# A change to a kernel

A Trainium2 kernel in raw Bass. Each change is traced through the code before it is run; then its result is given, and at the end why.

## The inputs

From the reference program:

~~~python
kernel_name = 'mk_seq_postln_d1_jaxref_r4_b59cee'
_drawn_inputs = setup_inputs
def setup_inputs(seed: int=0):
    np.random.seed(seed)
    _w = jnp.asarray
    def _L0_attn_setup():
        import jax, jax.numpy as jnp
        import numpy as np
        IN_FEATURES = 512
        HEAD_NUM = 64
        D = IN_FEATURES // HEAD_NUM
        SCALE = float(np.sqrt(D))
        key = jax.random.key(seed)
        ks = jax.random.split(key, 9)
        F = IN_FEATURES
        x = jax.random.normal(ks[0], (4, 256, F), dtype=jnp.float32)
        w = lambda k: jax.random.normal(k, (F, F), dtype=jnp.float32) * 0.02
        b = lambda k: jax.random.normal(k, (F,), dtype=jnp.float32) * 0.01
        return {'x': x, 'Wq': w(ks[1]), 'bq': b(ks[2]), 'Wk': w(ks[3]), 'bk': b(ks[4]), 'Wv': w(ks[5]), 'bv': b(ks[6]), 'Wo': w(ks[7]), 'bo': b(ks[8])}
    _L0_attn_in = _L0_attn_setup()
    def _L0_ffn_setup():
        import jax, jax.numpy as jnp
        import numpy as np
        TOPK = 6
        CAP = 256
        ROUTE_SCALE = 1.0
        key = jax.random.key(seed)
        k = jax.random.split(key, 6)
        B, T, C = (2, 512, 512)
        E, H, HS = (64, 64, 128)
        std = 0.01
        return {'x': jax.random.normal(k[0], (B, T, C), jnp.float32), 'w_gate': jax.random.normal(k[1], (C, E), jnp.float32) * std, 'w_shared_up': jax.random.normal(k[2], (C, 2 * HS), jnp.float32) * std, 'w_shared_down': jax.random.normal(k[3], (HS, C), jnp.float32) * std, 'w_up': jax.random.normal(k[4], (E, C, 2 * H), jnp.float32) * std, 'w_down': jax.random.normal(k[5], (E, H, C), jnp.float32) * std}
    _L0_ffn_in = _L0_ffn_setup()
    _d = {'L0_attn_x': _L0_attn_in['x'], 'L0_attn_Wq': _L0_attn_in['Wq'], 'L0_attn_bq': _L0_attn_in['bq'], 'L0_attn_Wk': _L0_attn_in['Wk'], 'L0_attn_bk': _L0_attn_in['bk'], 'L0_attn_Wv': _L0_attn_in['Wv'], 'L0_attn_bv': _L0_attn_in['bv'], 'L0_attn_Wo': _L0_attn_in['Wo'], 'L0_attn_bo': _L0_attn_in['bo'], 'L0_ffn_w_gate': _L0_ffn_in['w_gate'], 'L0_ffn_w_shared_up': _L0_ffn_in['w_shared_up'], 'L0_ffn_w_shared_down': _L0_ffn_in['w_shared_down'], 'L0_ffn_w_up': _L0_ffn_in['w_up'], 'L0_ffn_w_down': _L0_ffn_in['w_down']}
    _x0 = _d['L0_attn_x']
    _d['L0_attn_x'] = jax.random.normal(jax.random.fold_in(jax.random.key(seed), 1), (1, 2048, 512), dtype=_x0.dtype)
    del _x0
    return _d
def setup_inputs(seed=0):
    import zlib
    import numpy as np
    out = dict(_drawn_inputs(seed))
    spreads = {}
    factors = {'L0_attn_Wq': 8.0,
     'L0_attn_bq': 8.0,
     'L0_attn_Wk': 8.0,
     'L0_attn_bk': 8.0,
     'L0_attn_Wv': 7.693,
     'L0_attn_bv': 8.0,
     'L0_attn_Wo': 6.288,
     'L0_attn_bo': 5.907,
     'L0_ffn_w_gate': 8.0,
     'L0_ffn_w_shared_up': 8.0,
     'L0_ffn_w_shared_down': 8.0,
     'L0_ffn_w_up': 8.0,
     'L0_ffn_w_down': 8.0}
    for name, (base, spread) in spreads.items():
        noise = np.random.default_rng([zlib.crc32(name.encode()), seed]).standard_normal(out[name].shape)
        drawn = base * np.exp(spread * noise) if base else spread * noise
        out[name] = jnp.asarray(drawn.astype(out[name].dtype))
    for name, factor in factors.items():
        out[name] = (out[name] * factor).astype(out[name].dtype)
    return out
~~~

## The kernel

This version passes the check below. Parts that the changes do not touch are left out, as marked.

~~~python
from contextlib import ExitStack
import numpy as np
import concourse.bass as bass
from concourse import mybir
F32 = mybir.dt.float32
F32R = mybir.dt.float32r
BF16 = mybir.dt.bfloat16
U32 = mybir.dt.uint32
ALU = mybir.AluOpType
ACT = mybir.ActivationFunctionType
AX = mybir.AxisListType
P = 128
BANK = 512
# ... lines 14 to 24 left out
def build(nc, x, x_t, Wq, bq, Wk, bk, Wv, bv, Wo, bo, w_gate, w_sup, w_sdown, w_up, w_down, out):
    _, T, C = x.shape
    D = 64
    H = C // D
    SCALE = float(np.sqrt(8.0))
    E = w_gate.shape[2]
# ... lines 31 to 33 left out
    TOPK, CAP, EPS = 6, 256, 1e-5
    NT = T // P
    QC = 256
    QT = QC // P
    NCH = T // QC
# ... lines 39 to 41 left out
    WITH = C + TOPK
# ... lines 43 to 45 left out
    with ctx:
        def sb(name, shape, dt=F32, stack=ctx):
            return stack.enter_context(nc.sbuf_tensor(name, shape, dt))
        def sem(name):
            return ctx.enter_context(nc.semaphore(name))
        def hbm(name, shape, dt=F32):
            return nc.dram_tensor(name, shape, dt).ap()
        q_hbm = hbm("q_hbm", (H // 2, 2, P, T))
        x1_hbm = hbm("x1_hbm", (T, C))
# ... lines 55 to 60 stand in the diff
        ident = sb("ident", [P, P])
        code_row = sb("code_row", [P, NT, TOPK])
        zeros = sb("zeros", [P, ZW])
        weight_of = sb("weight_of", [P, NT, TOPK])
        half_neg = sb("half_neg", [P, 1])
        code_of = sb("code_of", [P, E], U32)
        att = ExitStack()
# ... lines 68 to 72 left out
        k_stack = sb("k_stack", [P, H, T], F32R, att)
        early = ExitStack()
        w_raw = [None] + [sb(f"w_raw{i}", [P, KC, C], F32, early) for i in (1, 2)]
        raw_k = ExitStack()
        w_raw[0] = sb("w_raw0", [P, KC, C], F32, raw_k)
# ... lines 78 to 80 left out
        q_hi.append(sb("q_hi1", [P, 2 * BANK], F32R, early))
# ... lines 82 to 87 left out
        bo_all = sb("bo_all", [P, C], F32, att)
        before = sb("before", [P, P], BF16, att)
        ones_bf = sb("ones_bf", [P, P], BF16, att)
        iota_e = sb("iota_e", [P, E], F32, att)
        count_so_far = sb("count_so_far", [P, E], BF16, att)
        row_min = sb("row_min", [P, 2, QT, 2], F32, att)
        row_sum = sb("row_sum", [P, 2, QT, 2], F32, att)
        row_inv = sb("row_inv", [P, QT], F32, att)
# ... lines 96 to 98 left out
        w_hi[0], w_lo[0] = (sb(name, [P, KC, C], F32R, pro) for name in ("w_hi0", "w_lo0"))
        v_rows = ExitStack()
        v_gap = sb("v_gap", [P, 2, C], F32, v_rows)
        v_plain = [sb(f"v_plain{i}", [P, 2, C], F32, v_rows) for i in range(2)]
        v_rows.close()
        w_hi[1], w_lo[1] = (sb(name, [P, KC, C], F32R, pro) for name in ("w_hi1", "w_lo1"))
        bias_k = sb("bias_k", [P, KC], F32, pro)
        bias_q = sb("bias_q", [P, KC], F32, pro)
        pro.close()
        prob = sb("prob", [P, 2, QT, T], F32, att)
# ... lines 109 to 114 stand in the diff
        resid = [sb(f"resid{i}", [P, WITH], F32, att) for i in range(QT)]
        x1_t = sb("x1_t", [P, KC, P], F32, att)
        moments = sb("moments", [P, 18], F32, att)
        stats = (moments[:, 0:6], moments[:, 6:12])
        mean_var, rstd = (moments[:, 12:14], moments[:, 14:16]), (moments[:, 16:17], moments[:, 17:18])
        class Routing:
            def __init__(self, name):
                small = sb(f"small{name}", [P, 1 + 4 * TOPK], F32, att)
# ... lines 123 to 125 left out
                self.score = sb(f"score{name}", [P, E], F32, att)
                self.top = sb(f"top{name}", [P, 8], F32, att)
                self.top_i = sb(f"top_i{name}", [P, 8], U32, att)
                self.picked = sb(f"picked{name}", [P, E], BF16, att)
            def over_turned(self, x1_t):
                self.x1_t = x1_t
                self.onehot = x1_t[:, 0:TOPK * E // P, :].rearrange("p a b -> p (a b)").rearrange(
                    "p (k e) -> p k e", e=E)
# ... lines 134 to 160 left out
        y_out = [sb(f"y_out{i}", [P, 2, C], F32, moe) for i in range(NY)]
        up_hi = [sb(f"up_hi{i}", [P, KC, 2 * HE], F32R, moe) for i in range(NU)]
        up_lo = [sb(f"up_lo{i}", [P, KC, 2 * HE], F32R, moe) for i in range(NU)]
        row_at = sb("row_at", [P, 2 * E], U32, moe)
        hit = [sb(f"hit{i}", [P, 2, 2, TOPK], U32, moe) for i in range(2)]
        NP, ND = 13 + DEFER, 6
        rows_hi.append(sb("rows_hi2", [P, KC, CAP], F32R, moe))
        rows_lo.append(sb("rows_lo2", [P, KC, CAP], F32R, moe))
        up_pairs += [sb(f"up_pair{i}", [P, 2, KC, 2 * HE], F32, moe) for i in range(NB // 2, 11)]
        down_w += [sb(f"down_w{i}", [2 * HE, C], F32, moe) for i in range(NB // 2, ND)]
        up_pairs += [sb(f"up_pair{i}", [P, 2, KC, 2 * HE], F32, moe) for i in range(11, 13)]
        moe.close()
        rows_hi.append(rows_behind[0])
        rows_lo.append(rows_behind[1])
        LATE_ROWS = (0, 1, 3)
        NG, BY_PE = 7, 3
        got = [sb(f"got{i}", [P, TOPK, C]) for i in range(NG)]
        f_stats = hid[0][:, 0:12].rearrange("p (t n) -> p t n", t=2)
        f_mv = hid[0][:, 12:12 + 2 * NT].rearrange("p (t n) -> p t n", n=2)
        f_rstd, f_shift = (hid[0][:, 44 + i * NT:44 + (i + 1) * NT] for i in range(2))
        g_const, g_lo, g_vlo, g_join, g_bias, g_root, g_count = (sem(f"pool_{n}") for n in (
# ... lines 182 to 192 stand in the diff
            "x_lo", "w_lo", "k_lo", "q_lo", "v_add", "v_lo"))
        v_min, v_lo, v_sum, v_inv, v_scaled = (sem(f"dve_{n}") for n in ("min", "p_lo", "sum", "inverse", "scaled"))
        v_resid, v_norm = sem("dve_resid"), sem("dve_norm")
        v_meas, v_route = [sem(f"dve_measure{j}") for j in range(2)], [sem(f"dve_route{j}") for j in range(2)]
        v_suplo, v_rlo, v_gate, v_hid, v_base = (sem(f"dve_{n}") for n in (
            "sup_lo", "rows_lo", "gate", "hid", "base"))
        v_acc, v_fin, a_out = sem("dve_acc"), sem("dve_final"), sem("act_out")
        a_diag, p_comb, v_rowat, v_code = sem("act_diag"), sem("pe_combined"), sem("dve_row_at"), sem("dve_code")
        d_x = [sem(f"dma_x{i}") for i in range(KC + 3)]
        d_w = [sem(f"dma_w{i}") for i in range(KC + 2)]
        d_bias, d_bv, d_once, d_wo, d_zero, d_sup = (sem(f"dma_{n}") for n in (
# ... lines 204 to 209 stand in the diff
        NI = SH + E
        for d in range(DEFER):
            unused = base[:, 2 * (SH - 1 + d):2 * (SH + d), :].rearrange("p t n -> p (t n)")
            up_pairs.append(unused.rearrange("p (g k h) -> p g k h", g=2, k=KC))
        d_r, d_up = [sem(f"dma_rows{b}") for b in range(NB)], [sem(f"dma_up{b}") for b in range(NP)]
        d_down = [sem(f"dma_down{b}") for b in range(ND)]
        d_yzero, d_fill = sem("dma_y_zero"), sem("dma_zero_block")
        d_y = [sem(f"dma_y{b}") for b in range(NY)]
        d_got = [sem(f"dma_got{i}") for i in range(NG)]
        d_last = [sem(f"dma_got_last{i}") for i in range(3)]
        d_o, v_last = sem("dma_out"), sem("dve_last")
        STEPS, LAG = 4, 6
        LAST = NCH * H * STEPS
        NS = NT // 2
# ... lines 224 to 250 left out
        def wait_bank(e, take, bank):
# ... lines 252 to 264 left out
            elif kind == "turn" and n % 2:
                e.wait_ge(a_copy, n // 2 + 1)
# ... lines 267 to 272 left out
            elif n < SH or n >= NI:
                e.wait_ge(v_base, n + 1 if n < SH else n - E + 1)
# ... lines 275 to 310 left out
        y_pieces = y_hbm.rearrange("(g p t) n -> g p (t n)", p=P, t=2)
        NZ, Z_EARLY = T * TOPK // (2 * P), 39
# ... lines 313 to 315 left out
        def prologue_over(e):
            e.wait_ge(p_v, NS)
            e.wait_ge(v_vlo, NS)
            e.wait_ge(g_vlo, NS)
            e.wait_ge(a_vhi, 2 * NS)
# ... lines 321 to 327 left out
        def attention_over(e):
            e.wait_ge(p_scores, LAST)
            e.wait_ge(p_pv, LAST)
        def head_out(e, m):
            if m % 2:
                e.wait_ge(d_feats, 16 * (m // 2 + 1))
            else:
                e.wait_ge(g_join, m + 1)
        def keys_under_rows(n):
            return (2 * (n + 1) * WITH - 1) // T
        def head_used(e, h):
            e.wait_ge(p_scores, (END * H + h) * STEPS + STEPS)
# ... lines 340 to 369 left out
        def load_rows(e, n):
# ... lines 371 to 376 left out
            elif n >= SH:
                rows_free(e, b, n - SH)
                if n < SH + NB:
                    for j in range(2):
                        e.wait_ge(d_scat[j], 16 * TOPK * NCH)
                e.dma_start(rows[b][:, :, :], disp_rows[n - SH]).then_inc(d_r[b], 16)
            else:
                head_used(e, keys_under_rows(n))
                e.wait_ge(d_st, 16 * (NT - 4))
                e.dma_start(rows[b][:, :, 0:C], x1_rows[n]).then_inc(d_r[b], 16)
        def up_w(g):
            return up_pairs[g // 2 % NP][:, g % 2, :, :]
        def load_up(e, pair):
# ... lines 390 to 394 left out
            elif pair >= NB // 2:
# ... lines 396 to 398 left out
                if 11 <= pair < 13:
                    e.wait_ge(p_proj, 2 * NCH)
# ... lines 401 to 404 left out
                if pair == 12:
                    for j in range(2):
                        e.wait_ge(v_route[j], K_ROUTE * NCH)
# ... lines 408 to 421 left out
        LAST_TILE, BESIDE, PIECES = NT - 1, NT - 4, 3
# ... lines 423 to 439 left out
        def sync(e):
# ... lines 441 to 455 left out
            e.dma_start(bv_all, bv.partition_broadcast(P)).then_inc(d_bv, 16)
            load_w(KC + 1)
            e.dma_start(wg_sb[:, :, :], w_gate[:, :, :]).then_inc(d_once, 16)
            e.dma_start(bo_all[:, :], bo.partition_broadcast(P)).then_inc(d_once, 16)
            e.wait_ge(g_const, 5)
            def zero_disp(pieces):
                for g in pieces:
                    e.dma_start(disp_pieces[g], zero_hbm).then_inc(d_zero, 16)
# ... lines 464 to 475 left out
            def load_q(m):
                c, h = divmod(m, H)
                if m >= 2:
                    e.wait_ge(p_scores, 4 * (m - 2) + 4)
# ... lines 480 to 488 left out
            def store_x1(t, j):
                e.wait_ge(v_norm, t + 1)
                e.dma_start(x1_hbm[t * P:(t + 1) * P, :], resid[j][:, 0:C]).then_inc(
# ... lines 492 to 499 left out
            def load_resid(c, j):
                if c == END:
                    head_used(e, keys_under_rows(NS - 1))
                elif c:
                    e.wait_ge(d_scat[j], 16 * TOPK * c)
                    e.wait_ge(d_st, 16 * 2 * c)
                e.dma_start(rows_of_chunk(c, j), x_tiles[c * QT + j]).then_inc(d_resid[j], 16)
            def load_for_shared(s):
# ... lines 508 to 510 left out
                elif s == 23:
                    for j in range(QT):
                        load_resid(END, j)
                elif s == 24:
                    head_used(e, 4)
                    e.dma_start(sup_w[:, :, :], w_sup[:, :, :]).then_inc(d_sup, 16)
                    e.dma_start(sdown_w[:, :], w_sdown).then_inc(d_sup, 16)
# ... lines 518 to 525 stand in the diff
                mv, uv = divmod(s - LAG - 1, STEPS)
                if mv >= 0 and uv == STEPS - 1:
                    e.wait_ge(v_scaled, mv + 1)
                    e.dma_start(moved[0:D, :], scaled[D:P, :]).then_inc(d_moved, 16)
                    if mv % H == H - 1 and mv // H < END:
                        jobs.append(chunk_end(mv // H))
                mj, uj = divmod(s - LAG - 2, STEPS)
                if mj >= 0 and uj == STEPS - 1 and mj % 2:
                    e.wait_ge(g_join, mj + 1)
                    e.dma_start(feats[D:P, (mj % H) // 2, :], moved[0:D, :]).then_inc(d_feats, 16)
                if s >= 30 and (s - 30) % 32 == 0 and (s - 30) // 32 < END:
                    load_resid((s - 30) // 32, 0)
                if s >= 40 and (s - 40) % 32 == 0:
                    load_resid((s - 40) // 32, 1)
                load_for_shared(s - END * H * STEPS)
# ... lines 541 to 550 stand in the diff
            for pair in range(NB // 2, NP):
                if pair != 12:
                    load_up(e, pair)
            for pair in range(NB // 2, ND):
                load_down(e, pair)
# ... lines 556 to 560 left out
            for n in range(SH - 2, NI):
# ... lines 562 to 564 left out
                for pair in range(ups, min(E // 2, (n + 2 * NP - SH + 4) // 2)):
# ... lines 566 to 568 left out
                if (n - SH) % 2 == 0 and ND <= pair < E // 2:
# ... lines 570 to 572 left out
            e.wait_ge(d_yzero, 16 * NZ)
            for b in range(NY):
                e.wait_ge(d_y[b], 32 * (E // NY))
# ... lines 576 to 587 left out
        def gpsimd(e):
            e.memset(ident[:, :], 0.0).then_inc(g_const, 1)
# ... lines 590 to 603 left out
            for g in range(NS):
                e.wait_ge(a_vhi, 2 * g + 2)
                src = v_plain[g % 2][:, 0, :].rearrange("p (h c) -> p h c", h=H)
                e.tensor_tensor(v_pair[:, 2 * g, :, D:P], src, v_pair[:, 2 * g, :, 0:D].bitcast(F32),
                                ALU.subtract).then_inc(g_vlo, 1)
# ... lines 609 to 620 left out
            def scatter(c, j, k):
                if k == 0:
                    e.wait_ge(v_code, 2 * c + j + 1)
                e.indirect_dma_start(
                    disp_hbm, bass.IndirectOffsetOnAxis(scat[j][:, k:k + 1], 0), sent_of_chunk(c, j), None,
                    bounds_check=E * CAP - 1, oob_is_err=False).then_inc(d_scat[j], 16)
            def chunk_end(c):
# ... lines 628 to 636 left out
                if c == 0:
                    e.wait_ge(d_zero, 16 * E)
# ... lines 639 to 667 left out
            for s in range(LAST + LAG + 2):
                r = s - LAG
                if 0 <= r < LAST and r % 2:
                    m, u = divmod(r, STEPS)
                    e.wait_ge(a_copy, r // 2 + 1)
                    e.tensor_tensor(p_lo[1][:, 2:4, :], prob[:, m % 2, :, (4 * u + 2) * P:(4 * u + 4) * P],
                                    p_hi[1][:, 2:4, :].bitcast(F32), ALU.subtract).then_inc(g_lo, 1)
                side_step(jobs)
                mv, uv = divmod(s - LAG - 1, STEPS)
# ... lines 677 to 685 left out
                if mj >= 0 and uj == STEPS - 1:
                    e.wait_ge(v_scaled, mj + 1)
# ... lines 688 to 696 left out
            for n in range(-LEAD, NI + 1):
# ... lines 698 to 706 left out
                for i in outputs_at(n):
                    if i == SH:
                        e.wait_ge(d_yzero, 16 * NZ)
# ... lines 710 to 718 left out
            for n, part in enumerate(FINAL):
# ... lines 720 to 728 left out
                e.tensor_tensor(f_shift[:, tiles], f_shift[:, tiles], f_rstd[:, tiles], ALU.mult).then_inc(g_froot, 1)
        def scalar(e):
            def split_weights(i):
# ... lines 732 to 735 left out
                e.activation(w_hi[m % 2][:, ks, :], w_raw[m][:, ks, :], ACT.Copy).then_inc(a_whi, 1)
            def split_x(i):
                g, ks = x_piece(i)
                e.wait_ge(d_x[i], 16)
                e.activation(x_hi[:, 4 * g:4 * g + 4, ks, :].rearrange("p t k q -> p k t q"),
                             x_raw[g][:, ks, :].rearrange("p k (t q) -> p k t q", t=4), ACT.Copy).then_inc(a_xhi, 1)
# ... lines 742 to 768 left out
            for g in range(NS):
# ... lines 770 to 773 left out
                for t in range(2):
                    e.activation(v_pair[:, 2 * g + t, :, 0:D],
                                 v_plain[g % 2][:, t, :].rearrange("p (h c) -> p h c", h=H),
                                 ACT.Copy).then_inc(a_vhi, 1)
            constants_in(e)
            def flip_x1(c, j):
# ... lines 780 to 784 left out
                e.activation(routing_of(c, j).x1_t[:, :, :], bank_of(c, j)[:, :].rearrange("p (k q) -> p k q", k=KC),
                             ACT.Copy).then_inc(a_x1t, 1)
# ... lines 787 to 811 left out
            for s in range(LAST + LAG + 2):
                r = s - LAG
                m, u = divmod(r, STEPS)
                if 0 <= r < LAST:
                    view = slot_of_take("turn", r)[:, :].rearrange("p (t q) -> p t q", t=4)
                    b = u % 2
                    if r >= 2:
                        e.wait_ge(p_pv, r - 1)
                    for half in range(2):
                        two = slice(2 * half, 2 * half + 2)
                        e.wait_ge(p_turned, 2 * r + half + 1)
                        e.activation(p_hi[b][:, two, :], view[:, two, :], ACT.Copy).then_inc(a_phi, 1)
                    if u % 2:
                        e.activation(prob[:, m % 2, :, (4 * u + 2) * P:(4 * u + 4) * P], view[:, 2:4, :],
                                     ACT.Copy).then_inc(a_copy, 1)
                side_step(jobs)
                mv, uv = divmod(s - LAG - 1, STEPS)
                if mv >= 0 and uv == STEPS - 1 and mv % H == H - 1 and mv // H < END:
                    jobs.append(chunk_end(mv // H))
                if s == LAST + 4:
                    e.wait_ge(d_sup, 32)
                    head_used(e, H - 1)
                    e.activation(sup_hi[:, :, :], sup_w[:, :, :], ACT.Copy).then_inc(a_suphi, 1)
                if 3 <= s < LAST + 3:
                    me, ue = divmod(s - 3, STEPS)
                    half, j = divmod(ue, QT)
                    e.wait_ge(v_min, 4 * me + 2 + j + 1)
                    keys = prob[:, me % 2, j, half * HALF:(half + 1) * HALF]
# ... lines 840 to 850 stand in the diff
                for f in flips_at(n):
                    e.wait_ge(p_flip, f + 1)
                    if f >= LEAD:
                        e.wait_ge(p_up, f - LEAD + 1)
                    e.activation(rows_hi[f % LEAD][:, :, :],
                                 slot_of_take("flip", f)[:, :].rearrange("p (k q) -> p k q", k=KC),
                                 ACT.Copy).then_inc(a_rhi, 1)
                for g in split_at(n):
# ... lines 859 to 861 left out
                    e.activation(up_hi[g % NU][:, :, :], up_w(g), ACT.Copy).then_inc(a_uphi, 1)
# ... lines 863 to 875 left out
                for i in outputs_at(n):
                    e.wait_ge(p_down, y_pair(i))
                    y_free(e, i)
                    e.activation(y_out[i % NY][:, :, :],
                                 slot_of_take("down", i)[:, :].rearrange("p (t n) -> p t n", t=2),
                                 ACT.Copy).then_inc(a_y, 1)
                side_step(jobs)
            for d in range(DEFER):
                e.wait_ge(p_flip, NI + d + 1)
                e.wait_ge(p_up, NI)
                e.activation(rows_hi[LATE_ROWS[d]][:, :, :],
                             slot_of_take("flip", NI + d)[:, :].rearrange("p (k q) -> p k q", k=KC),
                             ACT.Copy).then_inc(a_rhi, 1)
# ... lines 889 to 893 left out
            def make_diag(u):
                if u >= 2:
                    e.wait_ge(p_comb, u - 1)
                for i, k in enumerate(by_pe(u)):
                    e.activation(diag(u, i), ident[:, :], ACT.Copy, scale=weight_of[:, u, k:k + 1]).then_inc(a_diag, 1)
# ... lines 899 to 926 left out
        def vector(e):
# ... lines 928 to 966 left out
            def add_v(g):
                e.wait_ge(p_v, g + 1)
                if g >= 2:
                    e.wait_ge(v_vlo, g - 1)
                    e.wait_ge(g_vlo, g - 1)
                e.tensor_tensor(v_plain[g % 2][:, :, :],
                                slot_of_take("v", g)[:, :].rearrange("p (t n) -> p t n", t=2),
                                bv_all.unsqueeze(1).to_broadcast([P, 2, C]), ALU.add).then_inc(v_vadd, 1)
            def low_v(g):
                e.wait_ge(a_vhi, 2 * g + 2)
                e.tensor_tensor(v_pair[:, 2 * g + 1, :, D:P],
                                v_plain[g % 2][:, 1, :].rearrange("p (h c) -> p h c", h=H),
                                v_pair[:, 2 * g + 1, :, 0:D].bitcast(F32), ALU.subtract).then_inc(v_vlo, 1)
# ... lines 980 to 996 left out
            def normalize(c, j):
                e.wait_ge(g_root, 2 * c + j + 1)
                to = rows_of_chunk(c, j)
                e.tensor_scalar(to, to, mean_var[j][:, 0:1], rstd[j][:, 0:1],
                                ALU.subtract, ALU.mult).then_inc(v_norm, 1)
# ... lines 1002 to 1015 left out
            def mark(c, j):
# ... lines 1017 to 1019 left out
                e.tensor_tensor(
                    own.onehot[:, :, :], iota_e[:, :].unsqueeze(1).to_broadcast([P, TOPK, E]),
                    own.top_f[:, :].unsqueeze(2).to_broadcast([P, TOPK, E]), ALU.is_equal).then_inc(done, 1)
# ... lines 1023 to 1029 left out
            def write_codes(c, j):
                e.scalar_tensor_tensor(
                    out=sent_of_chunk(c, j)[:, C:WITH].bitcast(U32), in0=routing_of(c, j).top_f[:, :],
                    scalar=float(CODE_E), in1=code_row[:, 2 * c + j, :], op0=ALU.mult, op1=ALU.add).then_inc(v_code, 1)
            def pick_rank(c, j):
                own, done = routing_of(c, j), v_route[j]
                e.wait_ge(p_rank, 2 * c + j + 1)
                e.tensor_tensor(own.onehot[:, :, :], own.onehot[:, :, :],
                                bank_of(c, j)[:, 0:E].unsqueeze(1).to_broadcast([P, TOPK, E]),
                                ALU.mult).then_inc(done, 1)
# ... lines 1040 to 1043 left out
            def find_slots(c, j):
                own, done, at = routing_of(c, j), v_route[j], K_ROUTE * c
                e.wait_ge(done, at + 9)
                e.tensor_scalar(own.over[:, :], own.place[:, :], float(CAP), float(SKIP), ALU.is_ge,
                                ALU.mult).then_inc(done, 1)
                e.scalar_tensor_tensor(out=own.slot_f[:, :], in0=own.top_f[:, :], scalar=float(CAP),
                                       in1=own.place[:, :], op0=ALU.mult, op1=ALU.add).then_inc(done, 1)
# ... lines 1051 to 1058 left out
            def share(c, j):
                own, done, at = routing_of(c, j), v_route[j], K_ROUTE * c
                e.wait_ge(done, at + 14)
                e.tensor_scalar(own.top[:, 0:TOPK], own.top[:, 0:TOPK], own.top_sum[:, 0:1], None,
                                ALU.mult).then_inc(done, 1)
            def keep_weights(c, j):
                own = routing_of(c, j)
                e.wait_ge(v_route[j], K_ROUTE * c + 15)
                e.scalar_tensor_tensor(out=weight_of[:, 2 * c + j, :], in0=own.place[:, :], scalar=float(CAP),
                                       in1=own.top[:, 0:TOPK], op0=ALU.is_lt, op1=ALU.mult).then_inc(v_route[j], 1)
# ... lines 1069 to 1116 left out
            for s in range(LAST + LAG + 2):
                side_step(jobs)
                r = s - LAG
                m, u = divmod(r, STEPS)
                if 0 <= r < LAST:
                    b = u % 2
                    view = slot_of_take("turn", r)[:, :].rearrange("p (t q) -> p t q", t=4)
                    for half in range(2 - u % 2):
                        two = slice(2 * half, 2 * half + 2)
                        e.wait_ge(a_phi, 2 * r + half + 1)
                        e.tensor_tensor(p_lo[b][:, two, :], view[:, two, :], p_hi[b][:, two, :].bitcast(F32),
# ... lines 1128 to 1138 stand in the diff
                    e.wait_ge(a_suphi, 1)
                    e.tensor_tensor(sup_lo[:, :, :], sup_w[:, :, :], sup_hi[:, :, :].bitcast(F32),
                                    ALU.subtract).then_inc(v_suplo, 1)
                if s < LAST:
                    ms, us = divmod(s, STEPS)
                    half, j = divmod(us, QT)
                    e.wait_ge(p_scores, s + 1)
                    if ms >= 2:
                        e.wait_ge(p_turned, 2 * ((ms - 2) * 4 + 2 * half + 1) + 2)
# ... lines 1148 to 1150 left out
                    first = row_min[:, ms % 2, j, 0:1] if half else 3.0e38
                    e.tensor_scalar(
                        prob[:, ms % 2, j, half * HALF:(half + 1) * HALF], slot_of_take("scores", s)[:, :],
                        -1.0 / SCALE, first, ALU.mult, ALU.min,
                        accum_out=row_min[:, ms % 2, j, half:half + 1]).then_inc(v_min, 1)
                if s < V_LATE:
                    low_v(NS - V_LATE - 1 + s)
                    add_v(NS - V_LATE + s)
                elif s == V_LATE + 1:
# ... lines 1160 to 1165 stand in the diff
                    e.reciprocal(row_inv[:, :], row_inv[:, :]).then_inc(v_inv, 1)
                side_step(jobs)
            def add_base(n):
                group = group_of(n)
                e.wait_ge(p_down, n + 1)
                e.tensor_tensor(base[:, 2 * group:2 * group + 2, :],
                                slot_of_take("down", n)[:, :].rearrange("p (t n) -> p t n", t=2),
                                rows[rows_of_item(n)][:, :, 0:C], ALU.add).then_inc(v_base, 1)
            attention_over(e)
            jobs = [last_end(END)]
            for n in range(-LEAD, NI + 1):
                for f in flips_at(n):
# ... lines 1178 to 1184 left out
                    e.tensor_tensor(hit[pair % 2][:, :, :, :], rows_all[:, b:b + 2, :, C:WITH].bitcast(U32),
# ... lines 1186 to 1193 left out
                if 0 <= i < NI:
# ... lines 1195 to 1198 left out
                    if i < SH:
                        e.scalar_tensor_tensor(out=gate_g[o][0:width, :], in0=gate_e[o][0:width, :], scalar=1.0,
                                               in1=gate, op0=ALU.add, op1=ALU.mult).then_inc(v_gate, 1)
                        e.wait_ge(v_gate, i + 1)
                        e.scalar_tensor_tensor(out=target, in0=gate_g[o][0:width, :], scalar=0.5, in1=value,
                                               op0=ALU.mult, op1=ALU.mult).then_inc(v_hid, 1)
                    else:
                        e.tensor_tensor(target, gate_e[o][0:width, :], value, ALU.mult).then_inc(v_hid, 1)
# ... lines 1207 to 1221 left out
            for i in range(NI, NI + DEFER):
# ... lines 1223 to 1225 left out
                e.tensor_tensor(target, gate_e[i % 2][0:width, :], value, ALU.mult).then_inc(v_hid, 1)
            for i in range(NI, NI + DEFER):
                add_base(i)
            e.wait_ge(v_base, NS)
# ... lines 1230 to 1244 left out
            for n, part in enumerate(FINAL):
# ... lines 1246 to 1259 left out
                if LAST_TILE in part:
                    e.wait_ge(g_froot, 2 * n + 1)
                    e.tensor_scalar(base[:, LAST_TILE, :], base[:, LAST_TILE, :], f_mv[:, LAST_TILE, 0:1],
                                    f_rstd[:, LAST_TILE:LAST_TILE + 1], ALU.subtract, ALU.mult).then_inc(v_last, 1)
                else:
                    e.tensor_scalar(f_shift[:, tiles], f_mv[:, tiles, 0], -1.0, None, ALU.mult).then_inc(v_fin, 1)
        def tensor(e):
            def three_products(dst, weights, moving, done=None, first=lambda k: None):
                for k in range(KC):
                    first(k)
                    for n, (a, b) in enumerate(((0, 0), (0, 1), (1, 0))):
                        made = e.matmul(dst, weights[a](k), moving[b](k), start=(k, n) == (0, 0),
                                        stop=(k, n) == (KC - 1, 2))
                if done is not None:
                    made.then_inc(done, 1)
# ... lines 1275 to 1308 left out
            misc_read, late_read = [], [(v_scaled, NCH * H)]
            def reads_of(c, j):
                return late_read if c == END and j else misc_read
            def wait_misc(reads=misc_read):
                if reads:
                    e.wait_ge(*reads[-1])
            def out_project(c, j):
# ... lines 1316 to 1319 left out
                for k in range(KC):
                    made = e.matmul(bank_of(c, j)[:, :], feats[:, k, j * P:(j + 1) * P], wo_sb[:, k, :],
                                    start=k == 0, stop=k == KC - 1)
                made.then_inc(p_proj, 1)
                reads_of(c, j).append((v_resid, 2 * c + j + 1))
            def turn_x1(c, j):
                e.wait_ge(v_norm, 2 * c + j + 1)
                wait_misc(reads_of(c, j))
                for k in range(KC):
                    made = e.transpose(bank_of(c, j)[:, k * P:(k + 1) * P], rows_of_chunk(c, j)[:, k * P:(k + 1) * P],
                                       ident[:, :])
                made.then_inc(p_x1t, 1)
                reads_of(c, j).append((a_x1t, 2 * c + j + 1))
            def gate_scores(c, j):
                wait_misc(reads_of(c, j))
                for k in range(KC):
                    made = e.matmul(bank_of(c, j)[:, 0:E], routing_of(c, j).x1_t[:, k, :], wg_sb[:, k, :],
                                    start=k == 0, stop=k == KC - 1)
                made.then_inc(p_gate, 1)
                reads_of(c, j).append((a_score, 2 * c + j + 1))
            def rank(c, j):
# ... lines 1341 to 1345 left out
                e.matmul(bank[:, 0:E], ones_bf[:, :], count_so_far[:, :], start=False, stop=True).then_inc(p_rank, 1)
# ... lines 1347 to 1377 left out
            for s in range(LAST + LAG + 2):
                r = s - LAG
                m, u = divmod(r, STEPS)
                if 0 <= r < LAST:
# ... lines 1382 to 1384 left out
                    e.wait_ge(a_exp, 4 * m + 2 * (u // 2) + 2)
                    for t in range(4):
                        for j in range(QT):
                            made = e.transpose(view[:, t, j * P:(j + 1) * P],
                                               prob[:, m % 2, j, (4 * u + t) * P:(4 * u + t + 1) * P], ident[:, :])
                        if t % 2:
                            made.then_inc(p_turned, 1)
                if s < LAST:
# ... lines 1393 to 1396 left out
                    for n in range(2):
                        wait_bank(e, ("scores", s), n)
                        keys = slice(half * HALF + n * BANK, half * HALF + (n + 1) * BANK)
                        for part in range(2):
                            made = e.matmul(slot[:, n * BANK:(n + 1) * BANK], qs[:, part, j * P:(j + 1) * P],
                                            k_stack[:, ms % H, keys], start=part == 0, stop=part == 1)
                    made.then_inc(p_scores, 1)
# ... lines 1404 to 1407 left out
                mv, uv = divmod(rv, STEPS)
                if rv >= 0 and rv < LAST:
                    b = uv % 2
                    if rv == 0:
                        e.wait_ge(a_vhi, 2 * NS)
                        e.wait_ge(v_vlo, NS)
                        e.wait_ge(g_vlo, NS)
                    if uv == 0 and mv:
                        e.wait_ge(v_scaled, mv)
                    for t in range(4):
                        if t % 2 == 0:
                            e.wait_ge(a_phi, 2 * rv + t // 2 + 1)
# ... lines 1420 to 1424 left out
                        for part, src in enumerate((p_hi[b], p_lo[b])):
                            made = e.matmul(pv_acc[:, 0:QC], v_pair[:, kt, mv % H, :], src[:, t, :],
                                            start=kt == 0 and part == 0, stop=kt == NT - 1 and part == 1)
                    made.then_inc(p_pv, 1)
# ... lines 1429 to 1442 stand in the diff
                    e.wait_ge(v_norm, NT)
                else:
                    rows_in(e, f)
                wait_bank(e, ("flip", f), 0)
                wait_bank(e, ("flip", f), 1)
                for k in range(KC):
                    for t in range(2):
                        made = e.transpose(view[:, k, t, :], rows[rows_of_item(f)][:, t, k * P:(k + 1) * P], ident[:, :])
                made.then_inc(p_flip, 1)
# ... lines 1452 to 1463 left out
            def expert_up(i):
# ... lines 1465 to 1467 left out
                else:
                    wait_misc((late_read, misc_read)[(i - SH) % 2])
# ... lines 1470 to 1473 left out
            def shared_down(n):
# ... lines 1475 to 1478 left out
                for t in range(2):
                    made = e.matmul(slot[:, t * BANK:(t + 1) * BANK], hid[n % 2][:, t * P:(t + 1) * P],
                                    sdown_w[:, :], start=True, stop=True)
                made.then_inc(p_down, 1)
            def expert_down(items):
# ... lines 1484 to 1489 left out
                for t in range(2):
                    for i in items:
                        at = slice((i - SH) % 2 * HE, ((i - SH) % 2 + 1) * HE)
                        made = e.matmul(slot_of_take("down", i)[:, t * BANK:(t + 1) * BANK],
                                        hid[pair % 2][at, t * P:(t + 1) * P], down_w[pair % ND][at, :],
                                        start=True, stop=True)
                        if t:
                            made.then_inc(p_down, 1)
# ... lines 1498 to 1520 left out
            e.wait_ge(v_base, NS)
            e.wait_ge(a_y, E)
            for u in range(NT):
                if u >= 6:
                    e.wait_ge(v_acc, acc_before(u - 6) + 1)
                if u < BESIDE:
                    e.matmul(comb(u), ident[:, :], base[:, u, :], start=True, stop=False)
                for i, k in enumerate(by_pe(u)):
                    got_in(e, u, k)
                    e.wait_ge(a_diag, diag_before(u) + i + 1)
                    made = e.matmul(comb(u), diag(u, i), got[u % NG][:, k, :], start=i == 0 and u >= BESIDE,
                                    stop=k == by_pe(u)[-1])
                made.then_inc(p_comb, 1)
# ... lines 1534 to 1540 left out
        "L0_attn_Wo", "L0_attn_bo", "L0_ffn_w_gate", "L0_ffn_w_shared_up", "L0_ffn_w_shared_down",
        "L0_ffn_w_up", "L0_ffn_w_down"]
_BLOCKED = ["L0_attn_Wq", "L0_attn_Wk", "L0_attn_Wv", "L0_attn_Wo", "L0_ffn_w_gate", "L0_ffn_w_shared_up",
            "L0_ffn_w_up"]
_OUTS = [((1, 2048, 512), "float32")]
# ... lines 1546 to 1552 stand in the diff
    def pass_in(name, a):
        a = np.ascontiguousarray(a)
        arrays[name] = a
        args.append(nc.dram_tensor(name, a.shape, mybir.dt.from_np(a.dtype), kind="ExternalInput").ap())
    for name in _INS:
# ... lines 1558 to 1560 left out
        elif name in _BLOCKED:
# ... lines 1562 to 1567 left out
    for i, (shape, dtype) in enumerate(_OUTS):
        dt = mybir.dt.from_np(np.dtype(dtype))
        args.append(nc.dram_tensor(f"out_{i}", shape, dt, kind="ExternalOutput").ap())
# ... lines 1571 to 1573 left out
~~~

## The check

Each version is built for the chip and then run in the instruction-level simulator with its race detector on. The run must end, and the outputs must be finite and agree with the reference within bounds. A version can fail by a data race, a semaphore race, a deadlock, NaN or inf, wrong values, a read of memory that it has not written, or a refusal by the build. The simulator fills memory that was never written with NaN and refuses most reads of bytes that still belong to an earlier tile. The race detector takes semaphore waits and drains, with what follows from them, as order. Queue order serves between TensorE's matmuls and transposes, except in the row-tile case below; on another engine it does not order a compute instruction's write after an earlier compute instruction's read, whatever the distance. It also counts as data races, when nothing orders them, two engines on one PSUM bank and 32-partition quadrant, reads included; two matmuls from different row tiles of one tiling mode into one bank and quadrant; and two Pool instructions in which different Q7 cores both read or both write the same 16 partitions, the cores being counted from each operand's start partition. A wait on an engine's compute instruction covers its earlier compute instructions. Most reads of SBUF or PSUM bytes last written under another tensor's name are refused, padding included.

## Change 1, to the kernel above

~~~diff
--- before.py
+++ after.py
@@ -55,6 +55,7 @@
         disp_hbm = hbm("disp_hbm", (E * CAP, WITH))
         y_hbm = hbm("y_hbm", (T * TOPK, C))
         zero_hbm = hbm("zero_hbm", (P, 2 * WITH))
+        inv_hbm = hbm("inv_hbm", (2, P, QT))
         slots = [ctx.enter_context(nc.psum_tensor(f"slot{i}", [P, 2 * BANK], F32)) for i in range(3)]
         pv_acc = ctx.enter_context(nc.psum_tensor("pv_acc", [P, BANK], F32))
         misc = ctx.enter_context(nc.psum_tensor("misc", [P, BANK], F32))
@@ -109,6 +110,7 @@
         p_hi = [sb(f"p_hi{i}", [P, 4, QC], F32R, att) for i in range(2)]
         p_lo = [sb(f"p_lo{i}", [P, 4, QC], F32R, att) for i in range(2)]
         q_stack = [sb(f"q_stack{i}", [P, 2, QC], F32R, att) for i in range(2)]
+        inv_all = sb("inv_all", [P, QC], F32, att)
         scaled = sb("scaled", [P, QC], F32, att)
         moved = sb("moved", [P, QC], F32, att)
         feats = sb("feats", [P, H // 2, QC], F32, att)
@@ -182,11 +184,11 @@
             "const", "p_lo", "v_lo", "join", "bias", "root", "count"))
         g_wlo, g_froot, v_uplo = sem("pool_up_lo"), sem("pool_final_root"), sem("dve_up_lo")
         p_k, p_q, p_v = (sem(f"pe_{n}") for n in ("k", "q", "v"))
-        p_scores, p_turned, p_pv, p_spread = (sem(f"pe_{n}") for n in ("scores", "turned", "pv", "spread"))
+        p_scores, p_turned, p_pv = (sem(f"pe_{n}") for n in ("scores", "turned", "pv"))
         p_proj, p_x1t, p_gate, p_rank = (sem(f"pe_{n}") for n in ("proj", "x1_turned", "gate", "rank"))
         p_flip, p_up, p_down = (sem(f"pe_{n}") for n in ("rows_turned", "up", "down"))
         a_xhi, a_whi, a_khi, a_qhi, a_vhi = (sem(f"act_{n}") for n in ("x_hi", "w_hi", "k_hi", "q_hi", "v_hi"))
-        a_exp, a_phi, a_copy, a_spread = (sem(f"act_{n}") for n in ("exp", "p_hi", "p_copy", "spread"))
+        a_exp, a_phi, a_copy = (sem(f"act_{n}") for n in ("exp", "p_hi", "p_copy"))
         a_x1t, a_score = sem("act_x1_turned"), sem("act_score")
         a_suphi, a_rhi, a_uphi, a_gate, a_y = (sem(f"act_{n}") for n in ("sup_hi", "rows_hi", "up_hi", "gate", "y"))
         v_xlo, v_wlo, v_klo, v_qlo, v_vadd, v_vlo = (sem(f"dve_{n}") for n in (
@@ -204,6 +206,7 @@
             "bias", "bv", "once", "wo", "zero", "sup"))
         d_qst, d_q = [sem(f"dma_q_store{i}") for i in range(2)], [sem(f"dma_q{i}") for i in range(2)]
         d_moved, d_feats, d_st, d_st_late = (sem(f"dma_{n}") for n in ("moved", "feats", "x1_store", "x1_store_late"))
+        d_inv, d_spread = sem("dma_inverse_store"), sem("dma_inverse_spread")
         d_scat = [sem(f"dma_scatter{j}") for j in range(2)]
         d_resid = [sem(f"dma_resid{j}") for j in range(QT)]
         SH = NT // 2 - DEFER
@@ -518,8 +521,24 @@
                 elif s == 33:
                     for pair in range(NB // 2 - 1):
                         load_up(e, pair)
+            def store_inverse(m):
+                e.wait_ge(v_inv, m + 1)
+                if m >= 2:
+                    e.wait_ge(d_spread, 16 * (m - 1))
+                e.dma_start(inv_hbm[m % 2], row_inv[:, :]).then_inc(d_inv, 16)
+            def spread_inverse(m):
+                e.wait_ge(d_inv, 16 * (m + 1))
+                if m:
+                    e.wait_ge(v_scaled, m)
+                e.dma_start(inv_all[:, :], inv_hbm[m % 2].rearrange("p j -> (p j)").partition_broadcast(P)).then_inc(
+                    d_spread, 16)
             jobs = []
             for s in range(LAST + LAG + 2):
+                m, u = divmod(s - LAG, STEPS)
+                if s >= LAG and u == 1:
+                    store_inverse(m)
+                elif s >= LAG and u == 3:
+                    spread_inverse(m)
                 if s < LAST and s % STEPS == STEPS - 1 and s // STEPS + 2 < NCH * H:
                     load_q(s // STEPS + 2)
                 side_step(jobs)
@@ -541,10 +560,11 @@
                 if s == STEPS:
                     e.wait_ge(v_vadd, NS)
                     e.dma_start(wo_sb[:, :, :], Wo[:, :, :]).then_inc(d_wo, 16)
-                elif 2 * STEPS <= s < 2 * STEPS + E - Z_EARLY:
-                    zero_disp(range(Z_EARLY + s - 2 * STEPS, Z_EARLY + s - 2 * STEPS + 1))
-                elif s % 4 == 0 and E <= s < E + 4 * NZ:
-                    e.dma_start(y_pieces[(s - E) // 4], zero_hbm[:, 0:2 * C]).then_inc(d_yzero, 16)
+                elif s >= 2 * STEPS and s % STEPS < 2:
+                    first = Z_EARLY + 3 * (s // STEPS - 2) + 2 * (s % STEPS)
+                    zero_disp(range(first, min(first + 2 - s % STEPS, E)))
+                if s % STEPS == 1 and E <= s < E + STEPS * NZ:
+                    e.dma_start(y_pieces[(s - E) // STEPS], zero_hbm[:, 0:2 * C]).then_inc(d_yzero, 16)
                 side_step(jobs)
             for pair in range(NB // 2):
                 load_down(e, pair)
@@ -840,11 +860,6 @@
                     e.activation(keys, keys, ACT.Exp, bias=row_min[:, me % 2, j, 1:2], scale=-1.0,
                                  accum_out=row_sum[:, me % 2, j, half:half + 1]).then_inc(a_exp, 1)
                 side_step(jobs)
-                if 0 <= r < LAST and u == 3:
-                    e.wait_ge(p_spread, m + 1)
-                    if m:
-                        head_out(e, m - 1)
-                    e.activation(scaled[:, :], misc[:, 0:QC], ACT.Copy).then_inc(a_spread, 1)
             attention_over(e)
             jobs = [last_end(END)]
             for n in range(-LEAD, NI + 1):
@@ -1128,11 +1143,12 @@
                                         ALU.subtract).then_inc(v_lo, 1)
                 mv, uv = divmod(s - LAG - 1, STEPS)
                 if mv >= 0 and uv == STEPS - 1:
-                    e.wait_ge(a_spread, mv + 1)
+                    e.wait_ge(d_spread, 16 * (mv + 1))
                     e.wait_ge(p_pv, 4 * mv + 4)
                     if mv:
                         head_out(e, mv - 1)
-                    e.tensor_tensor(scaled[:, :], pv_acc[:, 0:QC], scaled[:, :], ALU.mult).then_inc(v_scaled, 1)
+                    e.tensor_tensor(scaled[:, :].rearrange("d (j p) -> d j p", j=QT), pv_acc[:, 0:QC].rearrange("d (j p) -> d j p", j=QT),
+                                    inv_all[:, :].rearrange("d (p j) -> d j p", j=QT), ALU.mult).then_inc(v_scaled, 1)
                     if mv % H == H - 1 and mv // H < END:
                         jobs.append(chunk_end(mv // H))
                 if s == LAST + 5:
@@ -1160,6 +1176,8 @@
                     low_v(NS - 1)
                 if 0 <= r < LAST and u == 1:
                     e.wait_ge(a_exp, 4 * m + 4)
+                    if m:
+                        e.wait_ge(d_inv, 16 * m)
                     e.tensor_tensor(row_inv[:, :], row_sum[:, m % 2, :, 0], row_sum[:, m % 2, :, 1],
                                     ALU.add).then_inc(v_sum, 1)
                     e.wait_ge(v_sum, m + 1)
@@ -1429,14 +1447,6 @@
                     if uv == STEPS - 1 and mv % H == H - 1 and mv // H < END:
                         jobs.append(chunk_end(mv // H))
                 side_step(jobs)
-                if 0 <= r < LAST and u == 3:
-                    e.wait_ge(v_inv, m + 1)
-                    wait_misc()
-                    for j in range(QT):
-                        made = e.transpose(misc[:, j * P:(j + 1) * P], row_inv[:, j:j + 1].to_broadcast([P, P]),
-                                           ident[:, :])
-                    made.then_inc(p_spread, 1)
-                    misc_read.append((a_spread, m + 1))
             def flip(f):
                 view = slot_of_take("flip", f)[:, :].rearrange("p (k t q) -> p k t q", k=KC, t=2)
                 if f == SH - 1:
@@ -1546,7 +1556,7 @@
 def kernel(**inputs):
     import concourse.bacc as _bacc
     from concourse.bass_utils import run_bass_kernel_spmd as _run
-    nc = _bacc.Bacc("TRN2", target_bir_lowering=False, num_devices=1)
+    nc = _bacc.Bacc("TRN2", target_bir_lowering=False, num_devices=1, dynamic_dma_scratch_size=8192)
     arrays, args = {}, []
     def by_partition(w):
         return np.moveaxis(w.reshape(w.shape[:-2] + (-1, P, w.shape[-1])), -3, -2)
~~~

### Trace

1. The diff, hunk by hunk.
 - `inv_hbm` (2, 128, 2) in DRAM is new.
 - `inv_all` [128, 256] F32 is new in `att`, 1024 bytes per partition.
 - Semaphores `p_spread` and `a_spread` go; `d_inv` and `d_spread` come.
 - Sync gains `store_inverse(m)` and `spread_inverse(m)`, called from its main loop.
 - The last `zero_disp` pieces and the `y_pieces` fills move to other steps.
 - Scalar loses its copy of `misc` into `scaled`.
 - Vector waits on `d_spread` and multiplies `pv_acc` by a rearranged `inv_all`; it also waits on `d_inv` before rewriting `row_inv`.
 - Tensor loses the two transposes into `misc` and one `misc_read` entry.
 - The builder gets `dynamic_dma_scratch_size=8192`.

2. Constants. T = 2048 and QC = 256 give NCH = 8. C = 512 and D = 64 give H = 8. STEPS = 4 and LAG = 6 give LAST = 8*8*4 = 256. The main loops are `range(LAST + LAG + 2)`, so s runs from 0 to 263. NZ = 2048*6/256 = 48 and E = 64.

3. Layout of the inverse. The store writes `row_inv[p, j]` to flat index 2p + j. The load broadcasts these 256 values to every partition. The multiply reads `"d (p j) -> d j p"` with j = 2, so output column j*128 + p takes element 2p + j. The transposes in tensor put query p of tile j at column `j * P + p`, so the pairing is right. The multiply has one PSUM input and one SBUF input on VectorE, both legal, and the output is in SBUF. The arithmetic agrees with the old path.

4. Ordering on `row_inv`. Is it overwritten while the store still reads it? Vector waits `d_inv, 16 * m` before the sum of head m, which means stores 0 to m-1 have landed. For m = 1 that is 16, from store 0 alone, because store 1 waits for `v_inv` 2. No other increment can meet that wait. The reciprocal has its own `v_sum` wait after the sum.

5. Ordering on `inv_hbm` and `inv_all`. Store m reuses half m % 2, last read by load m-2; `d_spread, 16 * (m - 1)` covers loads 0 to m-2. Load m-1 was issued only after `v_scaled` reached m-1, whose multiply had waited for `d_spread` 16*(m-1), so later increments cannot fill that count. Load m reads after `d_inv` 16*(m+1), and overwrites `inv_all` after `v_scaled` m, the multiply of head m-1. The full multiples of 16 are what the Trainium skill's DMA page asks for before data counts as landed. These three buffers are ordered.

6. Removed waits. Scalar lost `p_spread`, `head_out(m - 1)` and its write of `scaled`. Vector still runs `head_out(e, mv - 1)` before it writes `scaled`: for mv = 1 this is `g_join` 1, for mv = 2 it is `d_feats` 16. So the old readers of `scaled` are finished. On tensor, the attention and routing users of `misc` wait on the last entry of the list, and the removed write and its read leave together. Scalar's `p_hi` writes keep their own `p_pv` wait, and `pv_acc` keeps `v_scaled, mv`.

7. Zero fills. For s = 8: first = 39, pieces 39 and 40; s = 9: first = 41, piece 41. For s = 40: first = 39 + 24 = 63, `range(63, 64)`. For s = 41: `range(65, 64)` is empty. All of 39 to 63 are issued once, and 64 fills still meet `d_zero, 16 * E`. The last one moves from s = 32 to s = 40. Sync waits at s = 39 on `g_join` 8, so a Pool job that waited on `d_zero` before that join would close a cycle. The lines placing that wait among the yields are left out, so this stays undecided. The y fills run at s = 65, 69, ..., 253, indices 0 to 47, which is 48 = NZ.

8. Progress in the middle. For m = 0, the store is at s = 7 on sync and waits `v_inv` 1, which vector produces at its s = 7. That step needs scores of heads 0 and 1. At s = 7 `store_inverse(0)` comes before `load_q(3)`, but heads 0 to 2 need only earlier loads. The spread is at s = 9 and vector needs it at s = 10. For m = 30 the steps are 127, 129 and 130, with the same spacing. The last head, m = 63, stores at s = 6 + 252 + 1 = 259, spreads at 261, and vector multiplies at 262. The middle trips advance.

9. The end of the sync loop. The condition is `if s >= LAG and u == 1`, with no upper bound beside it, while vector has `if 0 <= r < LAST and u == 1`. Does sync call the store once too often? At s = 262, s - LAG = 256, so m = 64 and u = 0: nothing. At s = 263, s - LAG = 257, so m = 64 and u = 1: `store_inverse(64)` is called.

10. What that call needs. Its first line is `e.wait_ge(v_inv, m + 1)`, which is `v_inv` 65. The printed increment is on `e.reciprocal(row_inv[:, :], row_inv[:, :]).then_inc(v_inv, 1)`, under r < 256. It fires at r = 1, 5, ..., 253, which is 64 times. At vector's s = 263, r = 257 and the block is skipped. The count stays at 64 and no engine's printed code adds another. The wait cannot be met on any schedule.

11. What follows. Sync stands before its remaining work, among it the last DMA into `feats` (head 63, same trip), the `load_down` calls, `load_up(e, pair)` for later pairs and the later row loads of the routed experts. Tensor and scalar then starve as well. The kernel does not end.

12. Space. `inv_all` adds 1 KiB per partition, and halving the scratch from the 16 KiB the skill's SBUF page gives frees 8 KiB. The total cannot be formed from the printed lines, but the growth is smaller than the release. Whether the indirect scatters fit the smaller scratch is not shown.

13. Weighing. The data path, its buffers and its semaphores are ordered for heads 0 to 63. The call for a 65th head is certain and independent of timing, and it outranks the unseen placement of the `d_zero` wait, which would also be a hang. A refusal over the scratch size is possible but nothing printed supports it. The forecast is a deadlock, with sync waiting for `v_inv` 65.

Verdict before the run: it deadlocks (chance of passing: 3 in 100).

### Result

The version failed with a data race.

~~~text
RaceCondition: Single-core race (core 0)
WRITE(inv_all) without proper synchronization with prior op READ(v_plain0) which is Pool instruction #22, but this WRITE is only synchronized with Pool instructions through #21. The current op is SDMA packets on HWDGE queue of SP (qSPDynamicHW) engines 0,1,2,3,4,5,6,7,8,9,10,11,12,13,14,15 (#86 on engine 0).
Prior Instruction I-1561 :  PL TensorTensor wait:S[act_v_hi]>=14 out=[dt.float32r@v_pair_set+12352:[[16384, 128], [128, 8], [1, 64]]] in=[dt.float32@v_plain0_set:[[1024, 128], [1, 512]], dt.float32@v_pair_set+12288:[[16384, 128], [128, 8], [1, 64]]] op=AluOpType.subtract  update:S[pool_v_lo]++1
Current Instruction I-156 :  SP DMACopy wait:S[dma_inverse_store]>=16 out=[dt.float32@inv_all_set:[[256, 128], [1, 256]]] in=[dt.float32@inv_hbm_set:[[0, 128], [1, 256]]] queue=qSPDynamicHW mode=Copy oob_is_err=True cce_op=AluOpType.bypass single_packet=False ant_dge_precooked=True  update:S[dma_inverse_spread]+=16
~~~

## Trying a fix

The message says that the SP load of `inv_all`, waiting only `dma_inverse_store` 16, is `spread_inverse(0)`. It is ordered after Pool #21 but not after Pool #22, which reads `v_plain0`. That read waits `act_v_hi` 14, so 2g + 2 = 14 and g = 6, the last low-part subtraction on `v_plain[0]`. `v_rows` and `pro` are closed before `inv_all` is allocated, and the added `inv_all` line puts it on those bytes. For m = 0 the load has no `v_scaled` wait; `add_v(7)` only reaches `g_vlo` 6. The repair tried here lets all ACT, DVE and Pool users of the value rows finish before the first load. Waiting there keeps the layout and also covers later SP loads into shifted tiles. The separate fault of steps 9 to 11, `store_inverse(64)` waiting for `v_inv` 65, is bounded too.

~~~diff
--- before.py
+++ after.py
@@ -531,4 +531,8 @@
                 if m:
                     e.wait_ge(v_scaled, m)
+                else:
+                    e.wait_ge(a_vhi, 2 * NS)
+                    e.wait_ge(v_vlo, NS)
+                    e.wait_ge(g_vlo, NS)
                 e.dma_start(inv_all[:, :], inv_hbm[m % 2].rearrange("p j -> (p j)").partition_broadcast(P)).then_inc(
                     d_spread, 16)
@@ -536,5 +540,5 @@
             for s in range(LAST + LAG + 2):
                 m, u = divmod(s - LAG, STEPS)
-                if s >= LAG and u == 1:
+                if LAG <= s < LAST + LAG and u == 1:
                     store_inverse(m)
                 elif s >= LAG and u == 3:
~~~

The three final counts, 16, 8 and 8, put every value-row access before the load at s = 9. Tensor needs the same counts before `p_pv` 4, which vector awaits at s = 10, so they close no new cycle. The bounded call stores heads 0 to 63 only. No bytes are added. Still open are the unprinted place of Pool's `d_zero` wait, the smaller DMA scratch and the 1 KiB shift of later tiles; these are the main risk. Chance of passing: 77 in 100.

The patched version passed the check.

The run confirms that the race is gone and that every engine reaches its end, so the unseen `d_zero` wait and the smaller scratch did not stop this check; the patched version was not run on a chip. The waits cure the race. `a_vhi` 16 is redundant, since Pool's last `g_vlo` step waits for it, and the first load, with the SP work queued behind it, can no longer overlap the end of the value split. The bound was not tested alone.

## Why change 1 failed

Here the check requires a path of semaphore waits or drains to a DMA's write from the earlier compute instructions that read or wrote its bytes, under whatever name they were allocated. The skill's overview also calls unsynchronized concurrent access a real hazard. Before the change the first write of `scaled` waited for `p_spread`, which tensor likely gave after its prologue waits at `rv == 0`. The second rule: a wait must not ask for more increments than its producer makes.

On a chip a late Pool read could take inverses for v values, but Pool has long slack, so actual damage is unclear (not run).

The trace in hindsight. Step 5 went wrong. It closed with "These three buffers are ordered" after checking `inv_all` only against its own multiply, as if the new name had fresh bytes. `pro.close()` stands before `prob`, and `inv_all` follows it in `att`, so earlier owners such as `v_plain` had to be checked. Step 13 repeated the error when it called the buffers ordered for heads 0 to 63.

Step 6 listed the removed waits but missed what `p_spread` carried. The new `scaled` write keeps that order through `p_pv`; the DMA into `inv_all` had no such path.

Steps 9 and 10 hold. The hang is real by the code but was not reached in the first run; the race at m = 0 comes first. The patched version bounds the store call.

To carry over. When a new buffer, or a tile that it shifts, may take bytes of a closed stack, trace its first write back to the last reads and writes of the tensors that held those bytes, whichever engine or queue writes it. Check the m = 0 trip separately where `if m:` skips a wait.
